# A change to a kernel

A Trainium2 kernel in raw Bass. Each change is traced through the code before it is run; then its result is given, and at the end why.

## The inputs

The reference program's inputs, by name, type and shape:

~~~text
L0_attn_x: float32 [8, 512, 128]
L0_attn_W_DKV: float32 [128, 32]
L0_attn_W_UK: float32 [32, 128]
L0_attn_W_UV: float32 [32, 128]
L0_attn_W_UQ: float32 [128, 128]
L0_attn_W_O: float32 [128, 128]
L0_ffn_w_gate: float32 [352, 128]
L0_ffn_w_up: float32 [352, 128]
L0_ffn_w_down: float32 [128, 352]
L1_attn_qkv_w: float32 [384, 128]
L1_attn_qkv_b: float32 [384]
L1_attn_out_w: float32 [128, 128]
L1_attn_out_b: float32 [128]
L1_attn_decay_alpha: float32 [16]
L1_ffn_Wg: float32 [128, 32]
L1_ffn_W1: float32 [32, 128, 128]
L1_ffn_b1: float32 [32, 128]
L1_ffn_W2: float32 [32, 128, 128]
L1_ffn_b2: float32 [32, 128]
~~~

## The kernel

This version passes the check below. Parts that the changes do not touch are left out, as marked.

~~~python
from contextlib import ExitStack
import numpy as np
import concourse.bass as bass
from concourse import mybir
F32 = mybir.dt.float32
BF16 = mybir.dt.bfloat16
I32 = mybir.dt.int32
ALU = mybir.AluOpType
ACT = mybir.ActivationFunctionType
AX = mybir.AxisListType.X
P = 128
D = 128
SEQS = 8
T = 512
NT = T // P
TILES = SEQS * NT
HEADS = 16
# ... lines 18 to 22 left out
EXPERTS = 32
SLOT_TILES = 96
HALF = HEADS // 2
GROUP = 4
STEP_GROUPS = 3
# ... lines 28 to 37 stand in the diff
K_PARTS = (0, 1, 2, 0, 1, 0)
PRODUCT_ROWS = len(Q_PARTS) * HD
# ... lines 40 to 60 left out
def value_groups(layer):
    units = score_units(layer)[1]
# ... lines 63 to 78 left out
def script(k):
# ... lines 80 to 84 left out
    side = []
# ... lines 86 to 100 left out
    if routed_sequence(k) is not None:
        side += [("R", 0), ("R", 1), ("R", 2), ("R", 3), ("RN", 0), ("R", 4)]
        if routed_sequence(k) == SEQS - 1:
# ... lines 104 to 111 stand in the diff
    n_slots = max(len(units_a), 1)
    next_a = 0
# ... lines 114 to 139 left out
class Counts:
# ... lines 141 to 144 left out
    def at(self, k):
        return self.c[k]
MISC = ("PJ", "PN", "V", "MT", "OT", "ONT", "WO", "EX", "EH", "EY", "XT", "LG", "RN", "TE", "CT", "CB")
class Net:
    def __init__(self, nc, ins, out):
        self.nc, self.ins, self.out = nc, ins, out
        self.ctx = ExitStack()
    def sb(self, name, shape, dt=F32, ctx=None):
        return (ctx or self.ctx).enter_context(self.nc.sbuf_tensor(name, shape, dt))
    def pb(self, name, shape, dt=F32, ctx=None):
        return (ctx or self.ctx).enter_context(self.nc.psum_tensor(name, shape, dt))
    def sem(self, name, ctx=None):
        return (ctx or self.ctx).enter_context(self.nc.semaphore(name))
    def dram(self, name, shape, dt=F32):
        return self.nc.dram_tensor(name, shape, dt, kind="Internal").ap()
def load_constants(n, f):
    nc, I = n.nc, n.ins
    n.x = n.sb("x", [P, TILES, D])
    n.ident = n.sb("ident", [P, P])
# ... lines 164 to 168 left out
    n.zeros = n.sb("zeros", [P, T])
    n.ones_b = n.sb("ones_b", [P, P], BF16)
    n.upper = n.sb("upper", [P, P], BF16)
    n.xnT_dram = n.dram("xnT_dram", (SEQS, D, T))
# ... lines 173 to 181 stand in the diff
    n.memset_sem = n.sem("ones_set")
    n.Q = n.sb("Q", [ROWS, 4, HALF, T], BF16)
# ... lines 184 to 188 left out
    A = HEADS + 1
# ... lines 190 to 195 left out
    w_zeroed, w_loaded = n.sem("w_zeroed", f), n.sem("w_loaded", f)
    with ExitStack() as k, nc.Block() as block:
# ... lines 198 to 213 left out
        def _(sp):
            sp.dma_start(raw[:, 0:1], I["alpha_rows"]).then_inc(loaded, 16)
            sp.dma_start(raw[:, 1:A], I["alpha_all"]).then_inc(loaded, 16)
            sp.dma_start(pat[:], I["c_qpat"]).then_inc(loaded, 16)
            sp.dma_start(n.ident[:], I["c_ident"]).then_inc(n.x_sem, 16)
            for s in range(4):
                sp.dma_start(n.x[:, 8 * s:8 * s + 8, :], x_v[:, 8 * s:8 * s + 8, :]).then_inc(n.x_sem, 16)
# ... lines 221 to 225 left out
            for s, name in enumerate(("L0_ffn_w_gate", "L0_ffn_w_up")):
                for q in range(FFC):
                    m = P if q < 2 else rem
# ... lines 229 to 238 stand in the diff
                             (n.dist, "c_dist"), (n.upper, "c_upper")):
                pool.dma_start(dst[:], I[src]).then_inc(n.const_sem, 16)
        @block.vector
        def _(dve):
# ... lines 243 to 250 left out
            def then(ins):
                nonlocal step
                ins.then_inc(v, 1)
                step += 1
                dve.wait_ge(v, step)
# ... lines 256 to 277 left out
def quant_scales(dve, v, am, sc, rs, sem, base):
    dve.tensor_reduce(am, v, AX, ALU.max, apply_absolute_value=True).then_inc(sem, 1)
    dve.wait_ge(sem, base + 1)
    dve.tensor_scalar(sc, am, 1.0 / 6.0, 1e-12, ALU.mult, ALU.max).then_inc(sem, 1)
    dve.wait_ge(sem, base + 2)
    dve.reciprocal(rs, sc).then_inc(sem, 1)
def quant_grid(dve, v, rs, x, unit, sem, base):
    dve.wait_ge(sem, base + 3)
    dve.tensor_tensor(blocks(x), blocks(v), bc(rs, BLK), ALU.mult).then_inc(sem, 1)
    dve.wait_ge(sem, base + 4)
    dve.tensor_scalar(unit.bitcast(I32), x.bitcast(I32), EXPONENT, None, ALU.bitwise_and).then_inc(sem, 1)
    dve.wait_ge(sem, base + 5)
    dve.tensor_scalar(unit, unit, 1.0, ROUND_HALVES, ALU.max, ALU.mult).then_inc(sem, 1)
    dve.wait_ge(sem, base + 6)
    dve.tensor_tensor(x, x, unit, ALU.add).then_inc(sem, 1)
# ... lines 293 to 334 left out
    nc, I = n.nc, n.ins
# ... lines 336 to 384 left out
    for it in (-2, -1, 0, 1):
        iteration(it, 0)
    with engine.Fori(0, 2) as g:
        for it in (2, 3):
            iteration(it, g)
    for it in range(6, SEQS + 1):
        iteration(it, 0)
def ffn(n):
    nc = n.nc
    HW = NT * FF
    with ExitStack() as c:
# ... lines 396 to 414 left out
        S = {x: n.sem("ffn_" + x, c) for x in (
            "normed", "xn_turned", "xn_kept", "x_grid", "x_q", "xq_turned", "xq_kept", "gate_up", "silu",
            "h_ready", "h_grid", "h_q", "hq_turned", "hq_kept", "down", "added")}
        stored = [n.sem(f"ffn_xnT_stored{p}", c) for p in range(2)]
        slots_zeroed = n.sem("slots_zeroed", c)
        rem = FF - 2 * P
        with nc.Block() as block:
# ... lines 422 to 430 stand in the diff
                        sp.wait_ge(S["xn_kept"], b + 1)
                        sp.dma_start(n.xnT_dram[bass.ds(b, 1)].rearrange("o d t -> d (o t)"),
                                     xnT[:, p, :]).then_inc(stored[p], 16)
# ... lines 434 to 440 stand in the diff
                    base = QUANT_STEPS * b
# ... lines 442 to 445 left out
                def scale(w, b, p, turned):
# ... lines 447 to 449 left out
                    dve.tensor_tensor(blocks(buf[w + "t"][:, p]), blocks(buf[w + "n"][:]),
                                      bc(buf[w + "sc"][:], BLK), ALU.mult).then_inc(S[w + "_q"], 1)
                def sx(b, p):
                    if not (isinstance(b, int) and b < 2):
                        dve.wait_ge(S["xn_turned"], b - 1)
                    for i in range(NT):
                        tile = b * NT + i
                        dve.tensor_scalar(buf["xv"][:, p, i * D:(i + 1) * D],
                                          n.x[:, bass.ds(tile, 1), :].rearrange("p o k -> p (o k)"),
                                          n.mean[:, bass.ds(tile, 1)], n.rstd[:, bass.ds(tile, 1)],
                                          ALU.subtract, ALU.mult).then_inc(S["normed"], 1)
# ... lines 461 to 468 left out
                def multiply(b, p, tiles):
                    for i in tiles:
                        dve.wait_ge(S["silu"], NT * b + i + 1)
                        dve.tensor_tensor(buf["hv"][:, p, i * FF:(i + 1) * FF], ps_u[:, i % 2, 0:FF],
                                          silu[:, i % 2, :], ALU.mult).then_inc(S["h_ready"], 1)
# ... lines 474 to 477 left out
                def s10(b, p):
                    dve.wait_ge(S["down"], b + 1)
                    xv = n.x[:, bass.ds(b * NT, NT), :]
                    dve.tensor_tensor(xv, ps_d[:], xv, ALU.add).then_inc(S["added"], 1)
                run_ffn_steps(dve, [(0, sh), (1, sm), (0, sh_rest), (1, sm_rest), (2, sx), (-1, s10)])
                dve.wait_ge(S["added"], SEQS)
# ... lines 484 to 565 left out
def load_attention_weights(n, sp, layer):
    I, a = n.ins, n.aw[layer]
# ... lines 568 to 581 left out
    for dst, src in loads:
        sp.dma_start(dst, src).then_inc(n.aw_loaded[layer], 16)
# ... lines 584 to 597 left out
def attention(n):
    nc, I = n.nc, n.ins
    with ExitStack() as c:
        L = "a_"
# ... lines 602 to 618 left out
        psM = n.pb(L + "psM", [P, T], ctx=c)
        scr = n.dram(L + "stack", (2, 2, HEADS, PRODUCT_ROWS, T), BF16)
        a_ready = n.sem(L + "scores_for_max_ready", c)
        a_free = n.sem(L + "maxima_taken", c)
# ... lines 623 to 626 left out
        misc_free = n.sem(L + "misc_read", c)
# ... lines 628 to 636 left out
        xn1 = n.sb("xn1", [P, NT, D], ctx=c)
        xnT1 = n.sb("xnT1", [P, T], ctx=c)
        stats = n.sb("ln_stats", [P, NT, 6], ctx=c)
# ... lines 640 to 646 stand in the diff
            return Counts([sum(x[0] in kinds for x in scripts[k]) for k in range(STEPS)])
        nA, nB, nM, nO = counts("A"), counts("B"), counts(*MISC), counts("OC")
# ... lines 649 to 654 left out
        def misc_index(k, pos):
            return nM.at(k) + sum(x[0] in MISC for x in scripts[k][:pos])
        def find_misc(k, what):
            return misc_index(k, scripts[k].index(what))
# ... lines 659 to 661 left out
            return 32 * loads(half) + (16 if layer_of(half) == 1 else 0)
# ... lines 663 to 689 stand in the diff
                                         "slots_ready", "tile_experts_ready"))
# ... lines 691 to 704 stand in the diff
                def load_xnT(b):
                    src = n.xnT_dram if b < SEQS else n.xnT1_dram
                    sp.dma_start(xnT[:, b % 2, :], src[b % SEQS:b % SEQS + 1].rearrange("o d t -> d (o t)")
# ... lines 708 to 732 left out
                def load_weights(e, first_tile):
                    for t in range(GROUP):
                        x = sp.value_load(n.tile_expert[0:1, first_tile + t:first_tile + t + 1], min_val=0, max_val=EXPERTS - 1)
                        sp.dma_start(ew[:, e, t, :], I["expert_w"][bass.ds(x, 1)].rearrange("o d h -> d (o h)")
# ... lines 737 to 742 stand in the diff
                    if k == 0:
                        load_xnT(1)
                    for pos, (what, arg) in enumerate(scripts[k]):
# ... lines 746 to 754 left out
                        elif what == "MT":
                            sp.wait_ge(misc_free, misc_index(k, pos) + 1)
# ... lines 757 to 760 left out
                            if k % 2 == 0 and k // 2 + 1 < 2 * SEQS:
                                if k // 2 + 1 >= SEQS:
                                    sp.wait_ge(xnT1_stored, 16 * (k // 2 + 2 - SEQS))
# ... lines 764 to 774 stand in the diff
                            sp.dma_start(n.xnT1_dram[b:b + 1].rearrange("o d t -> d (o t)"), xnT1[:]).then_inc(xnT1_stored, 16)
                    if k + 2 < HALVES:
                        if k >= 2:
                            sp.wait_ge(b_ready, nB.at(k + 1))
# ... lines 779 to 781 left out
                        if LAYER_HALVES <= k + 2 < LAYER_HALVES + 4:
                            load_bias_rows(k + 2)
# ... lines 784 to 797 stand in the diff
                    step(k)
                sp.wait_ge(misc_free, nM.at(STEPS))
                store_x(SEQS - 1, SEQS)
                sp.wait_ge(out_stored, 16 * SEQS)
            @block.tensor
            def _(pe):
# ... lines 804 to 809 left out
                def step(k):
                    t = k % 2
                    for pos, (what, arg) in enumerate(scripts[k]):
                        if what in MISC:
                            idx = misc_index(k, pos)
                            if idx:
                                pe.wait_ge(misc_free, idx)
# ... lines 817 to 843 left out
                        elif what == "MT":
                            pe.wait_ge(max_split, 4 * nMT.at(k) + 4)
# ... lines 846 to 859 left out
                        elif what == "RN":
# ... lines 861 to 866 left out
                            for i in range(NT):
                                m = pe.matmul(psM[:, NT * E:(NT + 1) * E], n.ones_b[:], flat[:, i * E:(i + 1) * E],
                                              start=(i == 0), stop=(i == NT - 1))
# ... lines 870 to 876 stand in the diff
                                pe.wait_ge(combined, SEQS)
                            for i in range(NT):
                                m = pe.transpose(psM[0:E, i * P:(i + 1) * P], combine[:, arg * NT + i, :], n.ident[:])
                            m.then_inc(misc_ready, 1)
                        elif what == "CB":
                            for i in range(NT):
                                m = pe.matmul(psM[:, i * D:(i + 1) * D], ct[:, i * P:(i + 1) * P], n.b2[:], start=True, stop=True)
                            m.then_inc(misc_ready, 1)
# ... lines 885 to 891 stand in the diff
                            for i in range(GROUP):
                                m = pe.matmul(psM[:, i * P:(i + 1) * P], ew[:, arg, i, 0:D], xT[:, arg, i * P:(i + 1) * P],
# ... lines 894 to 900 left out
                        elif what == "A":
# ... lines 902 to 908 left out
                            if u >= 2:
                                pe.wait_ge(a_free, u - 1)
# ... lines 911 to 935 left out
                        elif what == "PV":
                            layer = layer_of(k - 2)
                            members = value_groups(layer)[arg]
                            if arg == 0 and nO.at(k):
                                pe.wait_ge(o_copied, nO.at(k))
                            pe.wait_ge(p_ready, nB.at(k) + members[-1] + 1)
# ... lines 942 to 972 left out
            def _(act):
                def project(k, pos, b, arg):
                    layer = b // SEQS
                    act.wait_ge(misc_ready, misc_index(k, pos) + 1)
                    if arg == "C":
                        act.activation(ckv[:, b % 2, :], psM[0:LATENT, :], ACT.Copy).then_inc(misc_free, 1)
# ... lines 979 to 989 left out
                    act.activation(parts[:, s, 0, :], psM[:], f, bias=bias, scale=scale).then_inc(misc_free, 1)
                def step(k):
# ... lines 992 to 995 left out
                    for pos, (what, arg) in enumerate(scripts[k]):
                        if what in ("PJ", "PN"):
                            project(k, pos, 0 if what == "PJ" else k // 2 + 1, arg)
                        elif what == "MT":
                            act.wait_ge(misc_ready, misc_index(k, pos) + 1)
                            if k > 2:
                                act.wait_ge(max_loaded[(k - 3) % 4], 48 * loads(k - 3))
                            act.activation(mparts[:, (k - 1) % 2, :], psM[0:3 * HALF, :], ACT.Copy).then_inc(misc_free, 1)
# ... lines 1004 to 1012 left out
                        elif what == "OC":
                            act.wait_ge(pv_done, nPV.at(k + 1))
# ... lines 1015 to 1018 left out
                        elif what == "XT":
                            act.wait_ge(misc_ready, misc_index(k, pos) + 1)
                            if finished(k):
                                act.wait_ge(xnT1_stored, 16 * finished(k))
                            act.activation(xnT1[:], psM[:], ACT.Copy).then_inc(misc_free, 1)
# ... lines 1024 to 1026 left out
                        elif what == "R" and arg == 3:
                            act.wait_ge(gap_ready, routed_sequence(k) + 1)
# ... lines 1029 to 1036 stand in the diff
                            act.wait_ge(misc_ready, misc_index(k, pos) + 1)
                            for i in range(GROUP):
                                m = act.activation(hT[:, arg, i * P:(i + 1) * P], psM[:, i * P:(i + 1) * P], ACT.Gelu,
                                                   bias=ew[:, arg, i, 2 * D:2 * D + 1])
                            m.then_inc(misc_free, 1)
                        elif what == "ONT":
                            act.wait_ge(misc_ready, misc_index(k, pos) + 1)
                            act.activation(ONT[:], psM[:], ACT.Copy).then_inc(misc_free, 1)
# ... lines 1045 to 1047 left out
            def _(dve):
                chained = 0
                def then(ins):
                    nonlocal chained
                    ins.then_inc(chain, 1)
                    chained += 1
                    dve.wait_ge(chain, chained)
# ... lines 1055 to 1061 left out
                def route(b, stage):
# ... lines 1063 to 1066 left out
                    if stage == 0:
                        then(dve.tensor_reduce(mx, logits[:], AX, ALU.max))
                        dve.tensor_tensor(pr[:], logits[:], bc(mx, E), ALU.subtract).then_inc(shifted, 1)
# ... lines 1070 to 1077 left out
                    elif stage == 3:
                        find_top(top2, id2, hot_b[1])
                        dve.tensor_tensor(count[:], hot_b[0], hot_b[1], ALU.add).then_inc(count_ready, 1)
                        dve.tensor_tensor(dif, top2, top1, ALU.subtract).then_inc(gap_ready, 1)
                    elif stage == 4:
# ... lines 1083 to 1088 left out
                        dve.tensor_tensor(combine[:, tiles, :], eq[:], pr[:], ALU.add).then_inc(combined, 1)
                def place(stage):
                    if stage == 0:
# ... lines 1092 to 1094 left out
                        then(dve.tensor_copy(ends[0][:], nt[:]))
                        for at, d in enumerate((1, 2, 4, 8, 16)):
# ... lines 1097 to 1103 stand in the diff
                        then(dve.tensor_scalar(first[:], first[:], float(P), None, ALU.mult))
                        then(dve.tensor_tensor(before[:], before[:], first[:].unsqueeze(1).broadcast_to([P, TILES, E]), ALU.add))
                    else:
                        j = stage - 1
# ... lines 1108 to 1120 stand in the diff
                    dve.tensor_tensor(f, f, msplit[:, :, 0, :], ALU.subtract).then_inc(max_split, 1)
                    dve.wait_ge(max_split, base + 2)
# ... lines 1123 to 1125 left out
                def step(k):
                    for pos, (what, arg) in enumerate(scripts[k]):
                        if what == "A":
# ... lines 1129 to 1132 left out
                            dve.wait_ge(a_ready, u + 1)
                            src = psA[:, u % 2, :, 0:w] if T // w == 1 else \
# ... lines 1135 to 1144 stand in the diff
                                dve.wait_ge(misc_ready, find_misc(k - 1, ("MT", 0)) + 1)
                            split_max(maxes[:, (k - 1) % 2], 4 * nMT.at(k))
                        elif what == "LS":
                            b = finished(k)
                            base = 12 * b
                            dve.wait_ge(misc_free, find_misc(k, ("WO", 0)) + 1)
# ... lines 1151 to 1153 left out
                            dve.tensor_tensor(mean[:], stats[:, :, 1], stats[:, :, 4], ALU.add).then_inc(ln_step, 1)
                            dve.tensor_tensor(dm[:], stats[:, :, 1], stats[:, :, 4], ALU.subtract).then_inc(ln_step, 1)
                            dve.tensor_tensor(m2[:], stats[:, :, 2], stats[:, :, 5], ALU.add).then_inc(ln_step, 1)
                            dve.wait_ge(ln_step, base + 7)
                            dve.tensor_scalar(mean[:], mean[:], 0.5, None, ALU.mult).then_inc(ln_step, 1)
                            dve.tensor_tensor(dm[:], dm[:], dm[:], ALU.mult).then_inc(ln_step, 1)
                            dve.wait_ge(ln_step, base + 9)
                            dve.scalar_tensor_tensor(m2[:], dm[:], float(P // 4), m2[:], ALU.mult, ALU.add).then_inc(ln_step, 1)
                            dve.wait_ge(ln_step, base + 10)
                            dve.tensor_scalar(m2[:], m2[:], 1.0 / D, EPS, ALU.mult, ALU.add).then_inc(ln_step, 1)
                        elif what == "LN":
# ... lines 1165 to 1168 left out
                            if b:
                                dve.wait_ge(xn_copied, b)
# ... lines 1171 to 1174 left out
                        elif what == "LG":
                            dve.wait_ge(misc_ready, misc_index(k, pos) + 1)
                            dve.tensor_copy(logits[:], psM[:, 0:NT * E].rearrange("p (i e) -> p i e", e=E)).then_inc(misc_free, 1)
                        elif what == "R":
                            if arg == 0:
                                dve.wait_ge(misc_free, find_misc(k - 1, ("LG", 0)) + 1)
                            route(routed_sequence(k), arg)
                        elif what == "RN":
                            b = routed_sequence(k)
                            dve.wait_ge(misc_ready, misc_index(k, pos) + 1)
# ... lines 1185 to 1187 left out
                            dve.tensor_tensor(run[:], psM[:, NT * E:(NT + 1) * E], run[:], ALU.add).then_inc(misc_free, 1)
                            dve.wait_ge(misc_free, misc_index(k, pos) + 1)
                        elif what == "F":
# ... lines 1191 to 1197 stand in the diff
                            dve.tensor_tensor(xv, psM[:].rearrange("p (i d) -> p i d", d=D), xv, ALU.add).then_inc(misc_free, 1)
                        elif what == "EX":
                            dve.wait_ge(misc_ready, misc_index(k, pos) + 1)
# ... lines 1201 to 1207 stand in the diff
                                dve.wait_ge(pv_done, nPV.at(k))
                            src = psM[:].rearrange("p (i r j d) -> p i r j d", i=NT, r=4, j=4)
                            for r in range(4):
# ... lines 1211 to 1216 stand in the diff
                            dve.reciprocal(rden[:, arg], o[:, :, den:den + 2]).then_inc(den_ready, 1)
                            dve.wait_ge(den_ready, ot_index(k, pos) + 1)
# ... lines 1219 to 1223 left out
                            ).then_inc(misc_free, 1)
                        elif what == "WO":
                            dve.wait_ge(misc_ready, misc_index(k, pos) + 1)
                            if k == STEPS - 1:
                                dve.wait_ge(added, 2 * TILES)
                            b = finished(k) % SEQS
                            xv = n.x[:, b * NT:(b + 1) * NT, :]
# ... lines 1231 to 1238 stand in the diff
                for k in range(STEPS):
                    step(k)
# ... lines 1241 to 1261 stand in the diff
                    pool.tensor_tensor(parts3[1], f, n.zeros[0:f.shape[0], :], ALU.add).then_inc(split_step, 1)
                    pool.wait_ge(split_step, base + 2)
                    pool.tensor_tensor(parts3[2], f, parts3[1], ALU.subtract).then_inc(done, 1)
                def step(k):
                    splits = nQK.at(k)
                    for pos, (what, arg) in enumerate(scripts[k]):
                        if what in ("PJ", "PN") and arg != "C":
                            pool.wait_ge(misc_free, misc_index(k, pos) + 1)
                            s = "QK".index(arg)
                            split(qkf[:, s, :], [parts[:, s, x, :] for x in range(3)], 2 * splits, parts_ready)
                            splits += 1
# ... lines 1273 to 1300 stand in the diff
    n = Net(nc, ins, out)
    with n.ctx:
        n.mean = n.sb("mean", [P, TILES])
        n.rstd = n.sb("rstd", [P, TILES])
        with ExitStack() as f:
            load_constants(n, f)
# ... lines 1307 to 1317 stand in the diff
          'L0_ffn_w_gate', 'L0_ffn_w_up', 'L0_ffn_w_down', 'L1_attn_qkv_w', 'L1_attn_qkv_b',
          'L1_attn_out_w', 'L1_attn_out_b', 'L1_attn_decay_alpha', 'L1_ffn_Wg', 'L1_ffn_W1', 'L1_ffn_b1',
          'L1_ffn_W2', 'L1_ffn_b2']
def const_arrays():
# ... lines 1322 to 1331 left out
    for kt in range(NT):
        sign = np.sign(t // P - kt)
# ... lines 1334 to 1339 stand in the diff
        "c_mask_k": np.where(up.T, NEG, 0).astype(np.float32),
        "c_dist": -np.abs(i[:, None] - i[None, :]).astype(np.float32),
        "c_upper": up.astype(np.float32),
# ... lines 1343 to 1349 stand in the diff
    from concourse.bass_utils import run_bass_kernel_spmd
    a = {k: np.ascontiguousarray(inputs[k]) for k in INPUTS}
# ... lines 1352 to 1360 left out
    ins = {k: nc.dram_tensor("in_" + k, v.shape, mybir.dt.from_np(v.dtype), kind="ExternalInput").ap()
# ... lines 1362 to 1366 left out
~~~

## The check

Each version is built for the chip and then run in the instruction-level simulator with its race detector on. The run must end, and the outputs must be finite and agree with the reference within bounds. A version can fail by a data race, a semaphore race, a deadlock, NaN or inf, wrong values, a read of memory that it has not written, or a refusal by the build. The simulator fills memory that was never written with NaN and refuses most reads of bytes that still belong to an earlier tile. The race detector takes semaphore waits and drains, with what follows from them, as order. Queue order serves between TensorE's matmuls and transposes, except in the row-tile case below; on another engine it does not order a compute instruction's write after an earlier compute instruction's read, whatever the distance. It also counts as data races, when nothing orders them, two engines on one PSUM bank and 32-partition quadrant, reads included; two matmuls from different row tiles of one tiling mode into one bank and quadrant; and two Pool instructions in which different Q7 cores both read or both write the same 16 partitions, the cores being counted from each operand's start partition. A wait on an engine's compute instruction covers its earlier compute instructions. Most reads of SBUF or PSUM bytes last written under another tensor's name are refused, padding included.

## Change 1, to the kernel above

~~~diff
--- before.py
+++ after.py
@@ -28,10 +28,11 @@
 LAYER_HALVES = 2 * SEQS
 HALVES = 2 * LAYER_HALVES
 STEPS = HALVES + 2
-EXPERT_STEPS = range(LAYER_HALVES + 6, LAYER_HALVES + 14)
-AFTER = EXPERT_STEPS[-1] + 1
+SCATTER_STEPS = range(LAYER_HALVES + 4, LAYER_HALVES + 8)
+EXPERT_STEPS = range(LAYER_HALVES + 8, LAYER_HALVES + 16)
 assert SLOT_TILES == STEP_GROUPS * GROUP * len(EXPERT_STEPS)
-LOAD_TILES = SLOT_TILES + STEP_GROUPS * GROUP
+ROW = D + 1
+NO_TOKEN = 2 * TILES * P
 EPS = 1e-5
 SCALE = float(1.0 / np.sqrt(np.float32(HD)))
 Q_PARTS = (0, 0, 0, 1, 1, 2)
@@ -104,8 +105,9 @@
             side += [("F", 0), ("TE", 0), ("F", 1), ("F", 2)]
     if k in EXPERT_STEPS:
         side += [(what, e) for what in ("EX", "EH", "EY") for e in range(STEP_GROUPS)]
-    if k in (AFTER, AFTER + 1):
-        side += [(what, b) for b in range(4 * (k - AFTER), 4 * (k - AFTER) + 4) for what in ("CT", "CB")]
+    if k in SCATTER_STEPS[1:3]:
+        first = 4 * (k - SCATTER_STEPS[1])
+        side += [(what, b) for b in range(first, first + 4) for what in ("CT", "CB")]
     done_b = 0
     groups = value_groups(layer_of(k - 2)) if units_b else []
     due = 0
@@ -173,9 +175,10 @@
     n.wg = n.sb("wg", [P, EXPERTS])
     n.b2 = n.sb("b2", [EXPERTS, D])
     n.expert = n.sb("expert", [P, EXPERTS])
-    n.slot_tile = n.sb("slot_tile", [LOAD_TILES, 1])
-    n.xs_dram = n.dram("xs", (LOAD_TILES * P, D))
-    n.ys_dram = n.dram("ys", (SLOT_TILES * P, D))
+    n.slot_tile = n.sb("slot_tile", [SLOT_TILES, 1])
+    n.xs_dram = n.dram("xs", (SLOT_TILES * P, ROW))
+    n.y_dram = n.dram("y", (NO_TOKEN + SLOT_TILES * P, D))
+    n.row_id = n.sb("row_id", [P, 2, TILES], I32)
     n.xnT1_dram = n.dram("xnT1_dram", (SEQS, D, T))
     n.const_sem = n.sem("constants_loaded")
     n.x_sem = n.sem("x_loaded")
@@ -229,10 +232,11 @@
                     sp.dma_start(w[0:m, (s * FFC + q) * D:(s * FFC + q + 1) * D],
                                  I[name][q * P:q * P + m, :]).then_inc(w_loaded, 16)
             sp.dma_start(w[:, 2 * FFC * D:], I["L0_ffn_w_down"]).then_inc(w_loaded, 16)
-            for dst, name in ((n.wg, "L1_ffn_Wg"), (n.b2, "L1_ffn_b2"), (n.expert, "c_expert"), (n.slot_tile, "c_slot_tile")):
+            for dst, name in ((n.wg, "L1_ffn_Wg"), (n.b2, "L1_ffn_b2"), (n.expert, "c_expert"), (n.slot_tile, "c_slot_tile"),
+                              (n.row_id, "c_row_id")):
                 sp.dma_start(dst[:], I[name]).then_inc(n.x_sem, 16)
             sp.wait_ge(w_loaded, 16 * 7)
-            sp.wait_ge(n.x_sem, 16 * 9)
+            sp.wait_ge(n.x_sem, 16 * 10)
         @block.gpsimd
         def _(pool):
             for dst, src in ((n.identb, "c_ident"), (n.mask_q, "c_mask_q"), (n.mask_k, "c_mask_k"),
@@ -422,9 +426,8 @@
             @block.sync
             def _(sp):
                 weights = load_attention_weights(n, sp, 0)
-                for s in range(LOAD_TILES // NT):
-                    sp.dma_start(n.xs_dram[s * NT * P:(s + 1) * NT * P].rearrange("(t p) d -> p t d", p=P),
-                                 n.zeros[:].rearrange("p (t d) -> p t d", d=D)).then_inc(slots_zeroed, 16)
+                for s in range(SLOT_TILES // NT):
+                    sp.dma_start(n.xs_dram[s * T:(s + 1) * T], n.ins["c_no_token"][s * T:(s + 1) * T]).then_inc(slots_zeroed, 16)
                 with sp.Fori(0, SEQS // 2) as g:
                     for p in range(2):
                         b = 2 * g + p
@@ -434,7 +437,7 @@
                 for p in range(2):
                     sp.wait_ge(stored[p], 16 * SEQS // 2)
                 sp.wait_ge(n.aw_loaded[0], weights)
-                sp.wait_ge(slots_zeroed, 16 * (LOAD_TILES // NT))
+                sp.wait_ge(slots_zeroed, 16 * (SLOT_TILES // NT))
             @block.vector
             def _(dve):
                 def quantise(w, b, p):
@@ -640,7 +643,8 @@
         mean, dm, m2, sd, rstd = (n.sb("ln_" + x, [P, NT], ctx=c) for x in ("mean", "dm", "m2", "sd", "rstd"))
         ln_step, sd_ready, xn_ready, xnT1_stored, eyes, bias_scaled, xn_copied = (
             n.sem(x, c) for x in ("ln_step", "sd_ready", "xn_ready", "xnT1_stored", "alpha_eyes", "bias_scaled", "xn_copied"))
-        xn_all = n.slots_flat[:, 0:TILES * D].rearrange("p (t d) -> p t d", d=D)
+        xn_all = n.slots_flat[:, 0:TILES * ROW].rearrange("p (t d) -> p t d", d=ROW)
+        ids = n.slots_flat[:, 0:TILES * ROW].bitcast(I32).rearrange("p (t d) -> p t d", d=ROW)[:, :, D]
         units = [score_units(x) for x in range(2)]
         scripts = [script(k) for k in range(STEPS)]
         def counts(*kinds):
@@ -663,27 +667,30 @@
         def finished(k):
             return (k - 4) // 2 if k % 2 == 0 else 2 * SEQS - 1
         G3 = STEP_GROUPS
-        xs = n.slots_flat[:, 0:G3 * GROUP * D].rearrange("p (e t d) -> p e t d", e=G3, t=GROUP)
+        xs = n.slots_flat[:, 0:G3 * GROUP * ROW].rearrange("p (e t d) -> p e t d", e=G3, t=GROUP)
+        xs_id = n.slots_flat[:, 0:G3 * GROUP * ROW].bitcast(I32).rearrange("p (e t d) -> p e t d", e=G3, t=GROUP)
         wsz = 2 * D + 1
-        w0 = G3 * GROUP * D
+        w0 = G3 * GROUP * ROW
         ew = n.slots_flat[:, w0:w0 + G3 * GROUP * wsz].rearrange("p (e t h) -> p e t h", e=G3, t=GROUP)
         x0 = w0 + G3 * GROUP * wsz
+        assert x0 + G3 * GROUP * P <= n.slots_flat.shape[1]
         xT = n.slots_flat[:, x0:x0 + G3 * GROUP * P].rearrange("p (e t) -> p e t", e=G3)
         hT, ys = xT, xs
-        got = n.slots_flat[:, 0:16 * 2 * D].rearrange("p (s j d) -> p s j d", j=2, d=D)
+        got = n.slots_flat[:, 0:4 * 2 * NT * D].rearrange("p (q j i d) -> p q j i d", q=4, j=2, i=NT)
         E = EXPERTS
         logits, pr, eq = (n.sb("r_" + x, [P, NT, E], ctx=c) for x in ("logits", "pr", "eq"))
         count = n.sb("r_count", [P, NT, E], BF16, ctx=c)
         small = n.sb("r_small", [P, 9, NT], ctx=c)
-        combine, before, work = (n.sb("r_" + x, [P, TILES, E], ctx=c) for x in ("combine", "before", "work"))
+        combine, before = (n.sb("r_" + x, [P, TILES, E], ctx=c) for x in ("combine", "before"))
         slot_sum = n.sb("r_slot_sum", [P, 2, TILES], ctx=c)
-        tail = TILES * D
+        tail = TILES * ROW
         hot = [n.slots_flat[:, tail + j * TILES * E // 2:tail + (j + 1) * TILES * E // 2].bitcast(BF16)
                .rearrange("p (t e) -> p t e", e=E) for j in range(2)]
+        work = n.slots_flat[:, tail + TILES * E:tail + 2 * TILES * E].rearrange("p (t e) -> p t e", e=E)
         run, nt, first = (n.sb("r_" + x, [P, E], ctx=c) for x in ("run", "nt", "first"))
         ends = [n.sb(f"r_ends{j}", [P, E], ctx=c) for j in range(2)]
-        cmp = n.sb("r_cmp", [LOAD_TILES, E], ctx=c)
-        te = n.sb("r_te", [LOAD_TILES, 1], ctx=c)
+        cmp = n.sb("r_cmp", [SLOT_TILES, E], ctx=c)
+        te = n.sb("r_te", [SLOT_TILES, 1], ctx=c)
         ct = n.slots_flat[0:E, tail:tail + T]
         chain, shifted, acted, gap_ready, count_ready, combined, slots_ready, te_ready = (
             n.sem("r_" + x, c) for x in ("chain", "shifted", "acted", "gap_ready", "count_ready", "combined",
@@ -691,14 +698,14 @@
         placed = n.sem("slots_filled", c)
         xs_loaded = [n.sem(f"slots_loaded{e}", c) for e in range(G3)]
         w_loaded = [n.sem(f"expert_loaded{e}", c) for e in range(G3)]
-        ys_stored = [n.sem(f"results_stored{e}", c) for e in range(G3)]
-        gathered = [n.sem(f"gathered{q}", c) for q in range(4)]
+        results_sent = [n.sem(f"results_sent{e}", c) for e in range(G3)]
+        ids_set = n.sem("row_ids_set", c)
+        results_loaded = [n.sem(f"results_loaded{q}", c) for q in range(4)]
         added = n.sem("choices_added", c)
         out_stored = n.sem("out_stored", c)
         out_v = n.out.rearrange("b (i p) d -> p (b i) d", p=P)
         def expert_round(k):
             return k - EXPERT_STEPS[0] + 1
-        ROUTED = 5 + 2 * (SEQS - 1)
         with nc.Block() as block:
             @block.sync
             def _(sp):
@@ -737,6 +744,11 @@
                                      ).then_inc(w_loaded[e], 16)
                 def slot_rows(dram, group):
                     return dram.rearrange("(g t p) d -> g p t d", t=GROUP, p=P)[group]
+                def load_results(b):
+                    for j in range(2):
+                        row = (j * TILES + b * NT) * P
+                        sp.dma_start(got[:, b % 4, j], n.y_dram[row:row + T].rearrange("(i p) d -> p i d", p=P)
+                                     ).then_inc(results_loaded[b % 4], 16)
                 def store_x(b0, b1):
                     sp.dma_start(out_v[:, b0 * NT:b1 * NT, :], n.x[:, b0 * NT:b1 * NT, :]).then_inc(out_stored, 16)
                 def step(k):
@@ -764,11 +776,11 @@
                                 load_xnT(k // 2 + 1)
                         elif what == "EY":
                             group = STEP_GROUPS * (k - EXPERT_STEPS[0]) + arg
-                            sp.wait_ge(misc_free, misc_index(k, pos) + 1)
-                            sp.dma_start(slot_rows(n.ys_dram, group), ys[:, arg]).then_inc(ys_stored[arg], 16)
-                            load_weights(arg, (group + STEP_GROUPS) * GROUP)
-                            sp.wait_ge(ys_stored[arg], 16 * expert_round(k))
-                            sp.dma_start(xs[:, arg], slot_rows(n.xs_dram, group + STEP_GROUPS)).then_inc(xs_loaded[arg], 16)
+                            if k != EXPERT_STEPS[-1]:
+                                sp.wait_ge(misc_free, misc_index(k, pos) + 1)
+                                load_weights(arg, (group + STEP_GROUPS) * GROUP)
+                                sp.wait_ge(results_sent[arg], 16 * GROUP * expert_round(k))
+                                sp.dma_start(xs[:, arg], slot_rows(n.xs_dram, group + STEP_GROUPS)).then_inc(xs_loaded[arg], 16)
                         elif what == "XT":
                             sp.wait_ge(misc_free, misc_index(k, pos) + 1)
                             b = finished(k)
@@ -784,14 +796,20 @@
                     if k == 3:
                         load_attention_weights(n, sp, 1)
                     if k == EXPERT_STEPS[0] - 1:
-                        sp.wait_ge(misc_free, find_misc(ROUTED, ("TE", 0)) + 1)
+                        sp.wait_ge(misc_free, find_misc(SCATTER_STEPS[2], ("CB", SEQS - 1)) + 1)
                         sp.wait_ge(placed, 16 * 2 * TILES)
                         for e in range(STEP_GROUPS):
                             sp.dma_start(xs[:, e], slot_rows(n.xs_dram, e)).then_inc(xs_loaded[e], 16)
                             load_weights(e, e * GROUP)
                     if k == HALVES:
-                        sp.wait_ge(added, 2 * TILES)
-                        for b in range(0, SEQS - 1):
+                        for e in range(STEP_GROUPS):
+                            sp.wait_ge(results_sent[e], 16 * GROUP * len(EXPERT_STEPS))
+                        for b in range(4):
+                            load_results(b)
+                        for b in range(SEQS - 1):
+                            sp.wait_ge(added, 2 * NT * (b + 1))
+                            if b < 4:
+                                load_results(b + 4)
                             store_x(b, b + 1)
                 load_xnT(0)
                 for k in range(STEPS):
@@ -870,7 +888,7 @@
                             m.then_inc(misc_ready, 1)
                         elif what == "TE":
                             pe.wait_ge(te_ready, 1)
-                            pe.matmul(psM[0:1, 0:LOAD_TILES], te[:], n.ident[0:LOAD_TILES, 0:LOAD_TILES],
+                            pe.matmul(psM[0:1, 0:SLOT_TILES], te[:], n.ident[0:SLOT_TILES, 0:SLOT_TILES],
                                       start=True, stop=True).then_inc(misc_ready, 1)
                         elif what == "CT":
                             if arg == 0:
@@ -885,7 +903,7 @@
                         elif what == "EX":
                             pe.wait_ge(xs_loaded[arg], 16 * expert_round(k))
                             for i in range(GROUP):
-                                m = pe.transpose(psM[:, i * P:(i + 1) * P], xs[:, arg, i, :], n.ident[:])
+                                m = pe.transpose(psM[:, i * P:(i + 1) * P], xs[:, arg, i, 0:D], n.ident[:])
                             m.then_inc(misc_ready, 1)
                         elif what == "EH":
                             pe.wait_ge(w_loaded[arg], 16 * GROUP * expert_round(k))
@@ -1029,8 +1047,7 @@
                             act.activation(small[:, 6, :], small[:, 6, :], ACT.Exp).then_inc(acted, 1)
                         elif what == "CT":
                             if arg == 0:
-                                for e in range(STEP_GROUPS):
-                                    act.wait_ge(w_loaded[e], 16 * GROUP * (len(EXPERT_STEPS) + 1))
+                                act.wait_ge(slots_ready, 2)
                             act.wait_ge(misc_ready, misc_index(k, pos) + 1)
                             act.activation(ct, psM[0:E, :], ACT.Copy).then_inc(misc_free, 1)
                         elif what == "EH":
@@ -1097,7 +1114,7 @@
                             src, dst = ends[at % 2], ends[1 - at % 2]
                             dve.tensor_copy(dst[:, 0:d], src[:, 0:d])
                             then(dve.tensor_tensor(dst[:, d:], src[:, d:], src[:, :E - d], ALU.add))
-                        then(dve.tensor_scalar(cmp[:], ends[1][0:LOAD_TILES, :], n.slot_tile[:], None, ALU.is_le))
+                        then(dve.tensor_scalar(cmp[:], ends[1][0:SLOT_TILES, :], n.slot_tile[:], None, ALU.is_le))
                         then(dve.tensor_reduce(te[:], cmp[:], AX, ALU.add))
                         dve.tensor_scalar(te[:], te[:], float(E - 1), None, ALU.min).then_inc(te_ready, 1)
                         then(dve.tensor_tensor(first[:], ends[1][:], nt[:], ALU.subtract))
@@ -1108,13 +1125,15 @@
                         then(dve.tensor_tensor(work[:], before[:], hot[j], ALU.mult))
                         then(dve.tensor_reduce(slot_sum[:, j, :], work[:], AX, ALU.add))
                         dve.tensor_copy(n.slots[:, j, :], slot_sum[:, j, :]).then_inc(slots_ready, 1)
-                def add_choices(t):
-                    dve.wait_ge(gathered[t // 4 % 4], 128 * (t // 16 + 1))
+                def add_choices(b):
+                    dve.wait_ge(results_loaded[b % 4], 32 * (b // 4 + 1))
                     for j in range(2):
-                        if j:
-                            dve.wait_ge(added, 2 * t + 1)
-                        dve.scalar_tensor_tensor(n.x[:, t, :], got[:, t % 16, j, :], n.weights[:, j, t:t + 1],
-                                                 n.x[:, t, :], ALU.mult, ALU.add).then_inc(added, 1)
+                        for i in range(NT):
+                            t = b * NT + i
+                            if j:
+                                dve.wait_ge(added, 2 * NT * b + i + 1)
+                            dve.scalar_tensor_tensor(n.x[:, t, :], got[:, b % 4, j, i, :], n.weights[:, j, t:t + 1],
+                                                     n.x[:, t, :], ALU.mult, ALU.add).then_inc(added, 1)
                 def split_max(f, base):
                     dve.tensor_copy(msplit[:, :, 0, :], f).then_inc(max_split, 1)
                     dve.wait_ge(max_split, base + 1)
@@ -1135,10 +1154,6 @@
                                 psA[:, u % 2].rearrange("p b (x w) -> p (b x) w", w=w)
                             dve.tensor_reduce(maxes[:, k % 2, i, heads[0]:heads[0] + len(heads)], src, AX,
                                               ALU.max, negate=True).then_inc(a_free, 1)
-                            if k == AFTER + 1:
-                                if arg == 0:
-                                    dve.wait_ge(misc_free, nM.at(k))
-                                add_choices(arg)
                         elif what == "MT":
                             dve.wait_ge(a_free, nA.at(k))
                             if k > 1:
@@ -1191,7 +1206,7 @@
                             place(arg)
                         elif what == "TE":
                             dve.wait_ge(misc_ready, misc_index(k, pos) + 1)
-                            dve.tensor_copy(n.tile_expert[:], psM[0:1, 0:LOAD_TILES]).then_inc(misc_free, 1)
+                            dve.tensor_copy(n.tile_expert[:], psM[0:1, 0:SLOT_TILES]).then_inc(misc_free, 1)
                         elif what == "CB":
                             dve.wait_ge(misc_ready, misc_index(k, pos) + 1)
                             xv = n.x[:, arg * NT:(arg + 1) * NT, :]
@@ -1201,7 +1216,7 @@
                             dve.tensor_copy(xT[:, arg], psM[:]).then_inc(misc_free, 1)
                         elif what == "EY":
                             dve.wait_ge(misc_ready, misc_index(k, pos) + 1)
-                            dve.tensor_copy(ys[:, arg].rearrange("p t d -> p (t d)"), psM[:]).then_inc(misc_free, 1)
+                            dve.tensor_copy(ys[:, arg, :, 0:D], psM[:].rearrange("p (t d) -> p t d", d=D)).then_inc(misc_free, 1)
                         elif what == "V":
                             dve.wait_ge(misc_ready, misc_index(k, pos) + 1)
                             if k > 2:
@@ -1211,6 +1226,9 @@
                                 m = dve.tensor_copy(V[:, (k // 2) % 2, :, r, :, HD * r:HD * (r + 1)], src[:, :, r])
                             m.then_inc(misc_free, 1)
                         elif what == "OT":
+                            if k == STEPS - 1 and arg == 1:
+                                for b in range(4, SEQS):
+                                    add_choices(b)
                             dve.wait_ge(misc_ready, misc_index(k, pos) + 1)
                             o = psM[:].rearrange("p (m w) -> p m w", w=32)
                             den, val = 16 * (1 - arg), 16 * arg
@@ -1231,8 +1249,8 @@
                             dve.tensor_tensor(xv, psM[:].rearrange("p (i d) -> p i d", i=NT), xv, ALU.add).then_inc(misc_free, 1)
                     if k == HALVES:
                         dve.wait_ge(misc_free, nM.at(k + 1))
-                        for t in range(16, TILES):
-                            add_choices(t)
+                        for b in range(4):
+                            add_choices(b)
                 dve.memset(run[:], 0.0).then_inc(chain, 1)
                 chained += 1
                 dve.wait_ge(chain, chained)
@@ -1241,21 +1259,19 @@
                 dve.wait_ge(misc_free, nM.at(STEPS))
             @block.gpsimd
             def _(pool):
-                placements = [(j, t) for j in range(2) for t in range(TILES)]
-                def scatter(from_, to):
-                    for j, t in placements[from_:to]:
+                def scatter(index):
+                    j, t = index // TILES, index % TILES
+                    pool.indirect_dma_start(
+                        out=n.xs_dram, out_offset=bass.IndirectOffsetOnAxis(ap=n.slots[:, j, t:t + 1], axis=0),
+                        in_=n.slots_flat[:, t * ROW:(t + 1) * ROW], in_offset=None).then_inc(placed, 16)
+                def set_ids(j):
+                    pool.tensor_copy(ids, n.row_id[:, j, :]).then_inc(ids_set, 1)
+                    pool.wait_ge(ids_set, j + 1)
+                def send_results(e):
+                    for i in range(GROUP):
                         pool.indirect_dma_start(
-                            out=n.xs_dram, out_offset=bass.IndirectOffsetOnAxis(ap=n.slots[:, j, t:t + 1], axis=0),
-                            in_=n.slots_flat[:, t * D:(t + 1) * D], in_offset=None).then_inc(placed, 16)
-                def gather(t0):
-                    for t in range(t0, t0 + 16):
-                        if t >= 16 and t % 4 == 0:
-                            pool.wait_ge(added, 2 * (t - 12))
-                        for j in range(2):
-                            pool.indirect_dma_start(
-                                out=got[:, t % 16, j, :], out_offset=None, in_=n.ys_dram,
-                                in_offset=bass.IndirectOffsetOnAxis(ap=n.slots[:, j, t:t + 1], axis=0)
-                            ).then_inc(gathered[t // 4 % 4], 16)
+                            out=n.y_dram, out_offset=bass.IndirectOffsetOnAxis(ap=xs_id[:, e, i, D:ROW], axis=0),
+                            in_=ys[:, e, i, 0:D], in_offset=None).then_inc(results_sent[e], 16)
                 def split(f, parts3, base, done):
                     pool.tensor_tensor(f, f, parts3[0], ALU.subtract).then_inc(split_step, 1)
                     pool.wait_ge(split_step, base + 1)
@@ -1273,28 +1289,25 @@
                         elif what == "LN":
                             b = finished(k)
                             pool.wait_ge(xn_ready, b + 1)
-                            pool.tensor_tensor(xn_all[:, b * NT:(b + 1) * NT, :], xn1[:],
+                            pool.tensor_tensor(xn_all[:, b * NT:(b + 1) * NT, 0:D], xn1[:],
                                                n.zeros[:].rearrange("p (i d) -> p i d", d=D), ALU.add).then_inc(xn_copied, 1)
+                        elif what == "A" and k in SCATTER_STEPS:
+                            index = len(units[1][0]) * (k - SCATTER_STEPS[0]) + arg
+                            if index % TILES == 0:
+                                pool.wait_ge(xn_copied, SEQS)
+                                if index:
+                                    pool.wait_ge(placed, 16 * TILES)
+                                set_ids(index // TILES)
+                                pool.wait_ge(slots_ready, index // TILES + 1)
+                            pool.wait_ge(a_free, nA.at(k) + arg)
+                            scatter(index)
+                        elif what == "EY":
+                            pool.wait_ge(misc_free, misc_index(k, pos) + 1)
+                            send_results(arg)
                     if 1 <= k <= 3:
                         pool.tensor_tensor(
                             n.alpha_eye[:, :, k - 1, :], n.ident[:].unsqueeze(1).broadcast_to([P, HEADS, P]),
                             n.alpha_parts[:, k - 1, 1:].unsqueeze(2).broadcast_to([P, HEADS, P]), ALU.mult).then_inc(eyes, 1)
-                    if k == ROUTED:
-                        pool.wait_ge(xn_copied, SEQS)
-                        pool.wait_ge(slots_ready, 1)
-                        scatter(0, 28)
-                    elif k == ROUTED + 1:
-                        scatter(28, 32)
-                        pool.wait_ge(slots_ready, 2)
-                        scatter(32, 64)
-                    elif k in (AFTER, AFTER + 1):
-                        if k == AFTER:
-                            pool.wait_ge(slots_ready, 2)
-                            for e in range(STEP_GROUPS):
-                                pool.wait_ge(ys_stored[e], 16 * len(EXPERT_STEPS))
-                                pool.wait_ge(xs_loaded[e], 16 * (len(EXPERT_STEPS) + 1))
-                                pool.wait_ge(w_loaded[e], 16 * GROUP * (len(EXPERT_STEPS) + 1))
-                        gather(16 * (k - AFTER))
                 for k in range(STEPS):
                     step(k)
 def program(nc, ins, out):
@@ -1307,11 +1320,11 @@
             layernorm_stats(n, 0)
             ffn(n)
         allocate_attention_weights(n, None, 1)
-        n.slots_flat = n.sb("slots_flat", [P, STEP_GROUPS * GROUP * (2 * D + 2 * D + 1)])
+        n.slots_flat = n.sb("slots_flat", [P, TILES * ROW + 2 * TILES * EXPERTS])
         n.alpha_eye = n.sb("alpha_eye", [P, HEADS, 3, P], BF16)
         n.slots = n.sb("slots", [P, 2, TILES], I32)
         n.weights = n.sb("weights", [P, 2, TILES])
-        n.tile_expert = n.sb("tile_expert", [1, LOAD_TILES], I32)
+        n.tile_expert = n.sb("tile_expert", [1, SLOT_TILES], I32)
         prepare_values(n)
         attention(n)
 INPUTS = ['L0_attn_x', 'L0_attn_W_DKV', 'L0_attn_W_UK', 'L0_attn_W_UV', 'L0_attn_W_UQ', 'L0_attn_W_O',
@@ -1334,6 +1347,8 @@
         pat[:, kt, 0] = sign
         pat[:, kt, 1] = -sign * (t - P * kt)
     up = (i[:, None] < i[None, :])
+    no_token = np.zeros((SLOT_TILES * P, ROW), np.int32)
+    no_token[:, D] = NO_TOKEN + np.arange(SLOT_TILES * P)
     return {
         "c_ident": np.eye(P, dtype=np.float32),
         "c_mask_q": np.where(up, NEG, 0).astype(np.float32),
@@ -1343,7 +1358,9 @@
         "c_krows": rows,
         "c_qpat": pat.reshape(P, T),
         "c_expert": np.broadcast_to(np.arange(EXPERTS, dtype=np.float32) - 2 * EXPERTS, (P, EXPERTS)).copy(),
-        "c_slot_tile": np.arange(LOAD_TILES, dtype=np.float32).reshape(LOAD_TILES, 1),
+        "c_row_id": (i[:, None, None] + P * np.arange(TILES) + TILES * P * np.arange(2)[:, None]).astype(np.int32),
+        "c_no_token": no_token.view(np.float32),
+        "c_slot_tile": np.arange(SLOT_TILES, dtype=np.float32).reshape(SLOT_TILES, 1),
     }
 def kernel(**inputs):
     import concourse.bacc as bacc
~~~

### Trace

1. Hunks in order.
- Constants: SCATTER_STEPS, later EXPERT_STEPS, ROW = 129, NO_TOKEN = 8192; LOAD_TILES removed.
- script: CT/CB move to two scatter steps.
- Allocation: slot_tile 96 rows, wider xs_dram, new y_dram and row_id; x_sem total 10.
- ffn: xs_dram is filled from c_no_token in DRAM, counted by slots_zeroed.
- Attention views: xn_all, ids, xs, xs_id, ew, xT, got, hot, work and ct are re-laid in slots_flat.
- Semaphores: ys_stored and gathered go; results_sent, ids_set and results_loaded arrive.
- SP: load_results, EY, the pre-expert block and the HALVES block.
- PE and ACT: TE and EX widths, and the CT wait. DVE: add_choices per sequence, moved; EY writes 128 of 129 columns.
- Pool: paced scatter, set_ids, send_results. Host: c_row_id, c_no_token.

2. Steps. SEQS = 8 gives LAYER_HALVES 16, HALVES 32, STEPS 34. SCATTER_STEPS is 20..23 and EXPERT_STEPS 24..31; 3*4*8 = 96, so the assert holds. CT/CB run at 21 (b 0..3) and 22 (b 4..7). The SP lookup `find_misc(SCATTER_STEPS[2], ("CB", SEQS - 1))` is step 22 with b = 7, which exists.

3. Layout of slots_flat, in floats: size 32*129 + 2*32*32 = 6176. xs is 0..1548, ew 1548..4632, xT 4632..6168, so the new assert holds. xn_all is 0..4128, hot[0] 4128..4640, hot[1] 4640..5152, work 5152..6176, ct 4128..4640, got 0..4096. The allocation grows by 80 bytes per partition, row_id adds 256 and the old work drops 4096.

4. Does ct overwrite hot[0] while DVE still reads it? ACT now has `act.wait_ge(slots_ready, 2)`; each slots_ready increment follows `then(...)` on the multiplication by hot and on the reduction of work. Closed. The ew load reaches 4632 and covers ct, but it waits for CB 7's misc_free at step 22, after PE has read ct. The xT writes at step 24 cover work and hot[1]; DVE waited on the chain after those reads.

5. Does the scatter cover 64 placements? `index = len(units[1][0]) * (k - 20) + arg` needs 16 layer-1 units; score_units is left out. The removed code gives the figure: `add_choices(arg)` on A at step 31 had to serve tiles 0..15 before tiles 16..31 at HALVES. So step 20 has indices 0..15, step 22 begins at 32, and step 23 ends at 63.

6. Scatter ordering. Index 0: Pool waits xn_copied 8, copies ids for j = 0, waits ids_set 1, then slots_ready 1. Index 32: could set_ids(1) overwrite ids still being read by scatters? `pool.wait_ge(placed, 16 * TILES)` is 512, the total of all 32 issued, so each has landed. Then ids_set 2 and slots_ready 2. The LN copy writes only columns 0:D and set_ids writes column D, so all 129 columns are written before a scatter reads them.

7. Can the pacing wait deadlock? `a_free >= nA.at(k) + arg` needs only A units before this one, on PE and DVE, whose split operands Pool produced earlier in its stream. SP waits for placed 1024 at the end of step 23, after its own script; PE's A work of step 23 uses loads issued before that. No cycle is visible.

8. Ids. c_row_id is p + 128t + 4096j with shape (128, 2, 32), matching row_id. The maximum is 8191 for tokens and 20479 for empty slots; y_dram has 8192 + 12288 = 20480 rows, in bounds. Indices within one DMA are distinct, as the Trainium skill's DMA page requires of a scatter. The int32 copy on Pool is exact for these ids. As floats the ids are tiny denormals, moved only by DMA; PE reads `xs[:, arg, i, 0:D]`.

9. Initial fill: 24 DMAs of 512 rows fill 12288 rows; slots_zeroed is awaited at 16*24. x_sem is one ident, four x and five constants: 10, as waited.

10. Expert rounds. At step 24, EY 0: DVE writes `ys[:, arg, :, 0:D]` and leaves the id column. Pool waits for that misc_free, then issues four scatters on results_sent[0]. SP waits 16*4*1 = 64 before reloading xs[:, 0], so neither data nor id is overwritten early. A middle round, step 27, waits 256. The last round skips both loads; the highest prefetched group is 3*6 + 2 + 3 = 23, tiles 92..95, inside 96. Nobody needs the old extra prefetch rows, since every wait of len + 1 was removed with it. The weights are reloaded after misc_free of EY, by which time PE and ACT have read the old ones.

11. Removed Pool waits at AFTER covered got over xs and ew. The replacement is SP's wait on results_sent 16*4*8 = 512 for every e; each send follows its EY, which follows the reads of xs and ew. Rows 0..8191 of y_dram have each been written by one token-choice pair, provided the slots fit: 8192 + 32*127 = 12256, within 12288.

12. Results. load_results(b) moves rows (j*32 + 4b)*128 + i*128 + p into got[p, b%4, j, i], agreeing with the id formula. Two DMAs bring 32; DVE waits 32*(b//4 + 1). For b = 4, SP first waits added 8, meaning all of b = 0 is consumed, so neither got nor the semaphore mixes rounds. In add_choices, j = 1 waits added 8b + i + 1, which covers the j = 0 write of that tile.

13. Does SP block step 33? In its HALVES block it waits added up to 56, which DVE reaches only in `OT` with arg 1 at step 33. DVE adds b 0..3 at the end of step 32 after misc_free nM.at(33); SP's loads 0..3 precede any wait on added. Loads 4..7 need added 8..32, all reached in step 32. Step 33 would need SP only for an item of its script; some SP branches and script's tail are left out. MT for half 31 falls in step 32, before the block, and the load at k + 2 is out of range, so no printed dependency closes a loop. That OT 1 occurs exactly once at step 33 is likewise not printed; `rden[:, arg]` with `16 * (1 - arg)` is consistent with it. WO then finds added 64.

14. Order on n.x. CB runs at 21 and 22, beside layer-1 WO writes. Each waits misc_ready, for which PE waited the previous misc_free, so DVE's read-modify-writes are ordered. store_x(6) follows added 56, and those adds follow misc_free nM.at(33), which covers WO of sequence 6. Sequence 7 is stored after the last misc_free; out_stored reaches 8*16.

15. Weighing. No printed line shows a fault. The residual risks, in order, are a hang from SP held through step 33 by an unprinted item, and OT 1 being absent or repeated. The riskiest new access is the reload of xs over ids still being used as scatter offsets, closed by `sp.wait_ge(results_sent[arg], 16 * GROUP * expert_round(k))`. The forecast is a pass.

Verdict before the run: it passes the check (chance of passing: 79 in 100).

### Result

The version passed the check. It also gave the right result on a Trainium2 chip.

## Why change 1 passed

A near version failed with a data race:

~~~text
RaceCondition: Single-core race (core 0)
WRITE(y) without proper synchronization with prior op WRITE(y) that updates results_sent0 to 32, but this WRITE only waited on results_sent0 >= 0. Both are SDMA packets (numbered per (queue, engine) ring, over the whole run, in the order their producers registered them): prior is packet #74 on SWDGE queue 0 (qPoolDynamic) engine 8; current is packet #76 on SWDGE queue 0 (qPoolDynamic) engine 8: same ring (engine 8), but no packet from #74 up to (not including) #76 carries DMB or WB, and a bit on the later packet itself orders nothing before it. Remedy: DMB or WB on the earlier packet (or one b [cut]
[cut]
~~~

From that version to this one:

~~~diff
--- before.py
+++ after.py
@@ -178,5 +178,5 @@
     n.slot_tile = n.sb("slot_tile", [SLOT_TILES, 1])
     n.xs_dram = n.dram("xs", (SLOT_TILES * P, ROW))
-    n.y_dram = n.dram("y", (NO_TOKEN + P, D))
+    n.y_dram = n.dram("y", (NO_TOKEN + SLOT_TILES * P, D))
     n.row_id = n.sb("row_id", [P, 2, TILES], I32)
     n.xnT1_dram = n.dram("xnT1_dram", (SEQS, D, T))
@@ -428,5 +428,5 @@
                 weights = load_attention_weights(n, sp, 0)
                 for s in range(SLOT_TILES // NT):
-                    sp.dma_start(n.xs_dram[s * NT * P:(s + 1) * NT * P], n.ins["c_no_token"]).then_inc(slots_zeroed, 16)
+                    sp.dma_start(n.xs_dram[s * T:(s + 1) * T], n.ins["c_no_token"][s * T:(s + 1) * T]).then_inc(slots_zeroed, 16)
                 with sp.Fori(0, SEQS // 2) as g:
                     for p in range(2):
@@ -1227,4 +1227,7 @@
                             m.then_inc(misc_free, 1)
                         elif what == "OT":
+                            if k == STEPS - 1 and arg == 1:
+                                for b in range(4, SEQS):
+                                    add_choices(b)
                             dve.wait_ge(misc_ready, misc_index(k, pos) + 1)
                             o = psM[:].rearrange("p (m w) -> p m w", w=32)
@@ -1245,7 +1248,7 @@
                             xv = n.x[:, b * NT:(b + 1) * NT, :]
                             dve.tensor_tensor(xv, psM[:].rearrange("p (i d) -> p i d", i=NT), xv, ALU.add).then_inc(misc_free, 1)
-                    if k >= HALVES:
+                    if k == HALVES:
                         dve.wait_ge(misc_free, nM.at(k + 1))
-                        for b in range(4 * (k - HALVES), 4 * (k - HALVES) + 4):
+                        for b in range(4):
                             add_choices(b)
                 dve.memset(run[:], 0.0).then_inc(chain, 1)
@@ -1345,6 +1348,6 @@
         pat[:, kt, 1] = -sign * (t - P * kt)
     up = (i[:, None] < i[None, :])
-    no_token = np.zeros((T, ROW), np.int32)
-    no_token[:, D] = NO_TOKEN + np.arange(T) % P
+    no_token = np.zeros((SLOT_TILES * P, ROW), np.int32)
+    no_token[:, D] = NO_TOKEN + np.arange(SLOT_TILES * P)
     return {
         "c_ident": np.eye(P, dtype=np.float32),
~~~

The easiest place to break is `send_results`. It issues GROUP = 4 indirect scatters into `n.y_dram` on results_sent[e] with no wait between them, so no row may be named by two of them. The row comes from each slot's id. Token ids run 0..8191 and differ per token and choice. Empty slots keep the id of the initial fill, and `no_token[:, D] = NO_TOKEN + np.arange(SLOT_TILES * P)` gives all 12288 slots their own row, 8192..20479, in a `y_dram` of 20480 rows.

The near version had `NO_TOKEN + np.arange(T) % P`, one 512-row block loaded into every part of xs_dram, and only P dump rows. Every empty slot on partition p, of whichever tile, named row 8192 + p. Its message shows a WRITE(y) that waited only on results_sent0 >= 0 after a prior WRITE(y) raising it to 32, on one ring. The pair is likely the second scatter of group 0 and a later one, sharing a dump row.

The rule is the skill's DMA page and the message alike: the ring alone does not order the writes of two descriptors on it. `load_results` reads only rows 0..8191, so wrong values from this race are unlikely; that version's chip run is not shown.

The trace in hindsight. The deciding fact is only half reached. Step 8 has the bounds, 20479 in 20480 rows, and distinct ids "within one DMA"; step 11 covers rows 0..8191. No step asks whether two unordered scatters can share an empty slot's row, which is what the near version failed on.

Step 4 is false in "covers ct": ew ends at 4632 and ct at 4640. The last eight floats fall to xT, written at step 24, after the CB reads. Its "cover work" is also short by eight floats, since xT ends at 6168 and work at 6176; that is harmless.

Step 5's 16 units are inferred from removed code, score_units being left out. Step 13 rests on left-out SP branches and script's tail; the pass settles its two doubts, a hang and a missing or repeated OT 1, for this program.

To carry over. When several indirect scatters into one DRAM tensor are issued without waits between them, check that row indices are distinct across all of them, rows for empty slots included, and not only within one DMA.
